# A change to a kernel

A Trainium2 kernel in raw Bass for eight cores. Each change is traced through the code before it is run; then its result is given, and at the end why.

## The inputs

From the reference program:

~~~python
kernel_name = 'mk_flamingo_gated_d2_seqx_r4_b06db5'
~~~

The reference program's inputs, by name, type and shape, before any split over the cores:

~~~text
x: float32 [16, 128, 256]
ctx_1024: float32 [16, 128, 256]
g_xattn: float32 [2]
g_ffn: float32 [2]
L0_xattn_W_Q: float32 [256, 1024]
L0_xattn_W_K: float32 [256, 1024]
L0_xattn_W_V: float32 [256, 1024]
L0_xattn_W_O: float32 [1024, 256]
L0_ffn_gate_w: float32 [32, 256]
L0_ffn_gate_up_w: float32 [32, 256, 256]
L0_ffn_down_w: float32 [32, 256, 128]
L1_xattn_Wq: float32 [256, 256]
L1_xattn_bq: float32 [256]
L1_xattn_Wk: float32 [256, 256]
L1_xattn_bk: float32 [256]
L1_xattn_Wv: float32 [256, 256]
L1_xattn_bv: float32 [256]
L1_ffn_router_w: float32 [4, 256]
L1_ffn_rn_g: float32 [256]
L1_ffn_rn_b: float32 [256]
L1_ffn_w1: float32 [4, 256, 512]
L1_ffn_ln_g: float32 [4, 512]
L1_ffn_ln_b: float32 [4, 512]
L1_ffn_w2: float32 [4, 512, 256]
L1_ffn_on_g: float32 [256]
L1_ffn_on_b: float32 [256]
~~~

## The kernel

This version passes the check below. Parts that the changes do not touch are left out, as marked.

~~~python
import itertools
from contextlib import ExitStack
import concourse.bass as bass
from concourse import mybir
F32 = mybir.dt.float32
F32R = mybir.dt.float32r
ALU = mybir.AluOpType
ACT = mybir.ActivationFunctionType
AX_X = mybir.AxisListType.X
CORES = 8
P = 128
D = 256
KC = D // P
SEQS, SEQ = 16, 128
TILES = SEQS // CORES
TOK = TILES * SEQ
# ... lines 17 to 21 left out
UC = UH // 2
EXPERTS, TOPK, XD = 32, 8, 128
UP = KC * 2 * XD
EW = UP + D
PAIRS = EXPERTS // 2
RAW_SLOTS = 3
SPLIT_SLOTS = 8
WK_PARTS, WQ_PARTS = ((0, 1), (1, 2), (2, 4), (4, 6), (6, 8)), ((0, 2), (2, 4), (4, 6), (6, 8))
WQ_POOL = 2
H_SLOTS = 3
# ... lines 32 to 41 stand in the diff
UNITS_H = [(0, 0), (1, 0), (0, 1), (1, 1)] + [(e, t) for e in range(2, E1) for t in range(TILES)]
UNIT_NO = {unit: i for i, unit in enumerate(UNITS_H)}
NORMS = ([("A", 2)] + [(f"{n}{t}", 1) for n in "BC" for t in range(TILES)] + [("H00", 1), ("H10", 1), ("R", 2)]
         + [(f"H{e}{t}", 1) for e, t in UNITS_H[2:]] + [(f"O{t}", 1) for t in range(TILES)])
NORM_NO = {name: n for n, (name, _) in enumerate(NORMS)}
COLUMNS = [norm for norm in NORMS if norm[0] != "R"] + [("R", 2)]
NORM_AT = {name: sum(k for _, k in COLUMNS[:n]) for n, (name, _) in enumerate(COLUMNS)}
NORM_TILES = sum(k for _, k in NORMS)
NARROW = ("g", "gate", "router", "bq", "bk", "rn_g", "rn_b", "ln_g", "ln_b")
# ... lines 51 to 57 stand in the diff
    with ExitStack() as stack:
        half_lines = itertools.count()
        def sb(name, shape, dt=F32, where=stack):
            return where.enter_context(nc.sbuf_tensor(name, shape, dt))
        def pair(name, shape, where=stack):
            return [sb(f"{name}_hi", shape, F32R, where), sb(f"{name}_lo", shape, F32R, where)]
        def half_line(where=stack):
            where.enter_context(nc.sbuf_tensor(f"half_line{next(half_lines)}", [P, 16], F32))
        def bank(name):
            return stack.enter_context(nc.psum_tensor(name, [P, 512], F32))
        def sems(names):
            return [stack.enter_context(nc.semaphore(n)) for n in names.split()]
        x = sb("x", [P, TILES, D])
        xn = sb("xn", [P, TILES, D])
# ... lines 72 to 74 left out
        xbT = pair("xbT", [P, KC, TOK])
# ... lines 76 to 82 left out
        half_line()
        ckT, cmT = sb("ckT", [P, KC, TOK]), sb("cmT", [P, KC, TOK])
        bq_wide = sb("bq_wide", [P, KC, P])
# ... lines 86 to 94 stand in the diff
        dstats, dmv = sb("dstats", [P, TILES, 6]), sb("dmv", [P, TILES, 2])
        eps_h, cmean = sb("eps_h", [P, TILES]), sb("cmean", [P, TILES])
        ones, warm = sb("ones", [P, P]), sb("warm", [P, 2])
        small = sb("small", [P, sum(SMALL.values())])
        vec, at = {}, 0
        for n, size in SMALL.items():
            vec[n], at = small[:, at:at + size], at + size
        graw = vec["g"]
        gate_raw = vec["gate"].rearrange("p (k e) -> p k e", k=KC)
        router = vec["router"].rearrange("p (k e) -> p k e", k=KC)
        stats, mv = sb("stats", [P, NORM_TILES, 6]), sb("mv", [P, NORM_TILES, 2])
        ve, rstd, shift = (sb(n, [P, NORM_TILES]) for n in ("ve", "rstd", "shift"))
        neghalf = sb("neghalf", [P, TILES])
        neg, sums, rinv = (sb(n, [P, UNITS, UC, 2]) for n in ("neg", "sums", "rinv"))
# ... lines 109 to 115 stand in the diff
        dlog, dex, drest, dtop = (sb(n, [P, TILES, 8]) for n in ("dlog", "dex", "drest", "dtop"))
        dw = sb("dw", [P, TILES, E1])
        with ExitStack() as a:
            w = {n: sb(n, [P, CH, KC, P], F32, a) for n in ("wk", "wq")} | {"wv": sb("wv", [P, KC, HD], F32, a)}
            wo = sb("wo", [P, CH, D], F32, a)
            kT, qT = (sb(n, [P, CH, TOK], F32, a) for n in ("kT", "qT"))
# ... lines 122 to 136 left out
        with ExitStack() as d:
            wd_raw = {n: sb(f"{n}_raw", [P, E1, KC * H1], F32, d) for n in ("w1", "w2")}
            w1 = pair("w1", [P, E1, KC * H1], d)
            z = sb("z", [P, 2, TILES, H1], F32, d)
            a32 = sb("a32", [P, 4, 2, TOK], F32, d)
            oacc, xb, oz, out = (sb(n, [P, TILES, D], F32, d) for n in ("oacc", "xb", "oz", "outs"))
# ... lines 143 to 145 left out
        with ExitStack() as b:
# ... lines 147 to 150 left out
            hx = pair("hx", [P, H_SLOTS, TOK], b)
        with ExitStack() as over_moe:
            sb("under_raw", [P, RAW_SLOTS, 2, EW], F32, over_moe)
            under = SPLIT_SLOTS * EW - KC * HD
            sb("under_hi", [P, under], F32, over_moe)
            wq_hi = sb("wq_hi", [P, CH, KC, P], F32R, over_moe)
            sb("under_lo", [P, under], F32, over_moe)
# ... lines 158 to 164 stand in the diff
            xcT = sb("xcT", [P, KC, TOK], F32, c)
            cp, cpT, bqk = (sb(n, [P, TILES, P], F32, c) for n in ("cp", "cpT", "bqk"))
            stack.push(c.pop_all())
        ring = [bank(f"ring{n}") for n in range(2)]
        sc = [bank(f"sc{n}") for n in range(4)]
        py = [bank(f"py{n}") for n in range(2)]
        x_in, wo_in, ak_in, av_in, aq_in, small_in, rows_in, w1_in, w2_in, out_done = sems(
            "x_in wo_in ak_in av_in aq_in small_in rows_in w1_in w2_in out_done")
        ctx_in, wv_in = sems("ctx_in0 ctx_in1"), sems("wv_in0 wv_in1")
        wk_in, wq_in = (sems(" ".join(f"{n}_in{c}" for c, _ in parts)) for n, parts in (("wk", WK_PARTS), ("wq", WQ_PARTS)))
        moe_in = sems(" ".join(f"moe_in{n}" for n in range(RAW_SLOTS)))
        const_done, tg_done, job_done, warm_done = sems("const_done tg_done job_done warm_done")
        st_done, mv_done, ve_done, rstd_done, shift_done, xn_done = sems("st_done mv_done ve_done rstd_done shift_done xn_done")
        ctx_hi, ctx_lo, xa_turned, xa_hi, wv_high, wv_split, wo_high, wo_split, c_hi, c_lo = sems(
            "ctx_high ctx_split xa_turned xa_hi wv_high wv_split wo_high wo_split c_high c_split")
        o_hi = sems("o_hi0 o_hi1 o_hi2 o_hi3")
        wq_high, wq_split = (sems(" ".join(f"{n}{c}" for c, _ in WQ_PARTS)) for n in ("wq_high", "wq_split"))
        kq_out, xa_out, s_done, neg_done, exp_done, rinv_done, vs_done, pv_done, o_out, o_done, xa_upd = sems(
            "kq_out xa_out s_done neg_done exp_done rinv_done vs_done pv_done o_out o_done xa_upd")
        xb_turned, xb_hi, xb_lo, gate_hi, gate_lo, blog_done, bsilu_done, b_step, share_done = sems(
            "xb_turned xb_hi xb_lo gate_hi gate_lo blog_done bsilu_done b_step share_done")
        whi_done, wlo_done, g_done, u_done, silu_done, h32_done, hhi_done, hlo_done, down_done = sems(
            "whi_done wlo_done g_done u_done silu_done h32_done hhi_done hlo_done down_done")
        y_done = sems("y_done0 y_done1")
        ckm_out, cv_done, cv_out, bq_done, xc_out, cs_done, cneg_done, cexp_done, cinv_done, cm_done, bv_done, cp_out, cu_done, xc_upd = sems(
# ... lines 190 to 211 stand in the diff
            return slice(t * P, t * P + P)
        def attended_bank(u):
            return sc[0] if u == UNITS - 1 else py[0]
        def second_bank(e, t):
            return sc[0][:, 0:D] if (e, t) == (E1 - 1, 1) else py[e % 2][:, t * D:t * D + D]
        def hidden_bank(i):
            return sc[(i + 2) % 4]
        def h_bank(e):
            return sc[2 + e % 2][:, TOK:2 * TOK]
        def down_bank(e, t):
# ... lines 222 to 228 stand in the diff
            for name, parts, sem in (("wk", WK_PARTS, wk_in), ("wq", WQ_PARTS, wq_in)):
                for n, ((c0, c1), landed) in enumerate(zip(parts, sem)):
                    sp.dma_start(w[name][:, c0:c1, :, :], dram[f"{name}{n}"]).then_inc(landed, 16)
# ... lines 232 to 242 left out
            for p in range(PAIRS):
# ... lines 244 to 248 left out
                if p in W1_AFTER:
                    e = W1_AFTER.index(p)
                    sp.dma_start(wd_raw["w1"][:, e, :], dram["w1"][e, :, :]).then_inc(w1_in, 16)
            for e in range(E1):
                sp.dma_start(wd_raw["w2"][:, e, :], dram["w2"][e, :, :]).then_inc(w2_in, 16)
            for t in range(TILES):
                sp.wait_ge(out_ready, t + 1)
# ... lines 256 to 258 left out
        def _(pool):
            pool.memset(ones[:, :], 1.0).then_inc(const_done, 1)
# ... lines 261 to 267 stand in the diff
                pool.wait_ge(ve_done, NORM_NO[name] + 1)
                n, k = NORM_AT[name], dict(NORMS)[name]
                pool.tensor_tensor(rstd[:, n:n + k], ve[:, n:n + k], neghalf[:, 0:k], ALU.pow).then_inc(rstd_done, 1)
            def weights_lo(e):
                pool.wait_ge(whi_done, e + 1)
                s = e % SPLIT_SLOTS
                if e == SPLIT_SLOTS - 3:
                    pool.wait_ge(job_done, done_value("V3"))
                pool.tensor_tensor(moe[1][:, s, :], moe_raw[:, e // 2 % RAW_SLOTS, e % 2, :], moe[0][:, s, :].bitcast(F32),
                                   ALU.subtract).then_inc(wlo_done, 1)
            def dense_lo(e):
                pool.wait_ge(wd_hi, e + 1)
                pool.tensor_tensor(w1[1][:, e, :], wd_raw["w1"][:, e, :], w1[0][:, e, :].bitcast(F32), ALU.subtract).then_inc(wd_lo, 1)
# ... lines 281 to 285 left out
            for half in range(2):
                pool.wait_ge(wv_high, half + 1)
                for k in range(KC):
                    at = (slice(None), k, slice(half * 512, half * 512 + 512))
                    pool.tensor_tensor(wv[1][at], w["wv"][at], wv[0][at].bitcast(F32), ALU.subtract).then_inc(wv_split, 1)
            for c in range(0, CH, 2):
                pool.wait_ge(wo_high, c // UC + 1)
                at = (slice(None), slice(c, c + 2))
                pool.tensor_tensor(wo_parts[1][at], wo[at], wo_parts[0][at].bitcast(F32), ALU.subtract).then_inc(wo_split, 1)
            for n, name in enumerate(("ak", "av")):
                pool.wait_ge(c_hi, n + 1)
                parts = (ak, av)[n]
                pool.tensor_tensor(parts[1][:, :, :], cw[name][:, :, :], parts[0][:, :, :].bitcast(F32), ALU.subtract).then_inc(c_lo, 1)
            for t in range(TILES):
# ... lines 300 to 302 left out
                pool.wait_ge(xn_done, NORM_AT[f"B{t}"] + 1)
            for e in range(2 * TILES, EXPERTS):
# ... lines 305 to 320 stand in the diff
                act.dma_start(ctxT[:, k, :], dram[f"ctxT{k}"]).then_inc(ctx_in[k], 16)
            def weights_hi(e):
# ... lines 323 to 325 left out
                act.activation(moe[0][:, e % SPLIT_SLOTS, :], moe_raw[:, e // 2 % RAW_SLOTS, e % 2, :], ACT.Copy).then_inc(whi_done, 1)
            def exps(u, halves=range(2)):
                b, c0 = unit(u)
                act.wait_ge(neg_done, u + 1)
                for j in halves:
                    for c in range(UC):
                        ins = act.activation(probs[:, b, 2 * (c0 + c) + j, :], sc[2 * (u % 2) + j][:, at_tile(c)], ACT.Exp,
                                             bias=neg[:, u, c, j:j + 1], accum_out=sums[:, u, c, j:j + 1])
# ... lines 334 to 347 left out
            def attended_hi(u):
                b, c0 = unit(u)
                act.wait_ge(pv_done, u + 1)
                act.activation(oT_parts[0][:, c0:c0 + UC, at_tile(b)], attended_bank(u)[:, :].rearrange("p (c n) -> p c n", c=UC),
                               ACT.Copy).then_inc(o_hi[u], 1)
            def c_weights_hi(parts, name, landed):
                act.wait_ge(landed, 16)
                act.activation(parts[0][:, :, :], cw[name][:, :, :], ACT.Copy).then_inc(c_hi, 1)
# ... lines 356 to 360 left out
            act.activation(xaT[0][:, :, :], sc[0][:, :].rearrange("p (k n) -> p k n", k=KC), ACT.Copy).then_inc(xa_hi, 1)
# ... lines 362 to 365 left out
            queries_out(0)
            queries_out(1)
# ... lines 368 to 374 stand in the diff
            c_weights_hi(ak, "ak", ak_in)
            exps(1)
# ... lines 377 to 388 left out
            act.activation(vec["bv"], vec["bv"], ACT.Copy, scale=tg[:, 1:2]).then_inc(bv_done, 1)
# ... lines 390 to 409 left out
            for e in range(EXPERTS):
# ... lines 411 to 413 left out
                act.activation(silu[:, e % 2, :], sc[e % 2][:, 0:TOK], ACT.Silu).then_inc(silu_done, 1)
                if e == 0:
                    weights_hi(SPLIT_SLOTS - 2)
                    act.wait_ge(blog_done, 1)
                    act.activation(below[:, :, :], blog[:, :, :], ACT.Silu).then_inc(bsilu_done, 1)
                    act.activation(above[:, :, :], blog[:, :, :], ACT.Silu, scale=minus_one[:, 0:1]).then_inc(bsilu_done, 1)
                if e == 1:
                    weights_hi(SPLIT_SLOTS - 1)
                if e >= 2 and e + SPLIT_SLOTS - 2 < EXPERTS:
# ... lines 423 to 426 left out
                act.activation(hx[0][:, e % H_SLOTS, :], h_bank(e), ACT.Copy).then_inc(hhi_done, 1)
                if 0 <= e - DENSE_FROM < E1:
# ... lines 429 to 435 stand in the diff
                    act.activation(w2[0][:, n, :], wd_raw["w2"][:, n, :], ACT.Copy).then_inc(w2_hi, 1)
            act.activation(warm[:, 1:2], neghalf[:, 0:1], ACT.Exp).then_inc(warm_done, 1)
            def x_c(t):
                act.wait_ge(job_done, done_value(f"XC{t}"))
                act.activation(xcT[:, :, at_tile(t)], bank_of(f"XC{t}")[:, 0:D].rearrange("p (k n) -> p k n", k=KC),
                               ACT.Copy).then_inc(xc_out, 1)
# ... lines 442 to 445 left out
            def c_turned(t):
                act.wait_ge(job_done, done_value(f"CP{t}"))
                act.activation(cpT[:, t, :], bank_of(f"CP{t}")[:, 0:P], ACT.Copy).then_inc(cp_out, 1)
            def fold(n):
                act.activation(vec[n], vec[n], ACT.Copy, scale=tg[:, 3:4]).then_inc(fold_done, 1)
# ... lines 451 to 462 left out
            def normalise(i):
                e, t = UNITS_H[i]
                at = NORM_AT[f"H{e}{t}"]
# ... lines 466 to 468 left out
                act.activation(z[:, e % 2, t, :], hidden_bank(i)[:, :], ACT.Identity, scale=rstd[:, at:at + 1],
                               bias=shift[:, at:at + 1]).then_inc(z_done, 1)
            def relu(e):
                for h in range(2):
                    name, n = f"Z{e}{h}", 2 * e + h
                    act.wait_ge(job_done, done_value(name))
                    if n >= 4:
                        act.wait_ge(ax_lo, n - 3)
                    for c in range(2):
                        k = e * HC1 + 2 * h + c
                        act.activation(a32[:, n % 4, c, :], bank_of(name)[:, c * TOK:c * TOK + TOK], ACT.Relu,
                                       scale=vec["ln_g"][:, k:k + 1], bias=vec["ln_b"][:, k:k + 1]).then_inc(a32_done, 1)
            for i in range(2 * TILES):
                normalise(i)
            act.wait_ge(dlog_done, 1)
            act.activation(dex[:, :, 0:E1], dlog[:, :, 0:E1], ACT.Exp).then_inc(dex_done, 1)
# ... lines 485 to 487 left out
            normalise(5)
            relu(2)
# ... lines 490 to 495 stand in the diff
                n, k = NORM_AT[name], dict(NORMS)[name]
                for t in range(k):
                    if ready is not None:
                        dve.wait_ge(*ready(t))
                    dve.bn_stats(stats[:, n + t, :], src(t)).then_inc(st_done, 1)
            def reduced(name, eps=EPS_LN):
                n, k = NORM_AT[name], dict(NORMS)[name]
                for t in range(k):
                    dve.wait_ge(st_done, n + t + 1)
                    dve.bn_aggr(mv[:, n + t, :], stats[:, n + t, :]).then_inc(mv_done, 1)
                dve.wait_ge(mv_done, n + k)
                dve.tensor_scalar(ve[:, n:n + k], mv[:, n:n + k, 1], eps, None, ALU.add).then_inc(ve_done, 1)
            def moments(name, src, ready=None):
                measured(name, src, ready)
                reduced(name)
# ... lines 511 to 530 left out
            dve.tensor_tensor(xaT[1][:, :, :], sc[0][:, :].rearrange("p (k n) -> p k n", k=KC), xaT[0][:, :, :].bitcast(F32),
                              ALU.subtract).then_inc(xa_out, 1)
# ... lines 533 to 537 left out
            for half in range(2):
                dve.wait_ge(wv_in[half], 16)
                at = (slice(None), slice(None), slice(half * 512, half * 512 + 512))
                dve.tensor_copy(wv[0][at], w["wv"][at]).then_inc(wv_high, 1)
            def small_weights():
                dve.wait_ge(small_in, 16)
                for n, by in enumerate(("rn_g", "rn_b")):
                    dve.tensor_tensor(rscaled[:, :, n, :], router, vec[by].unsqueeze(2).broadcast_to([P, KC, E1]), ALU.mult
                                      ).then_inc(rscaled_done, 1)
# ... lines 547 to 555 stand in the diff
                at = (slice(None), slice(half * UC, half * UC + UC))
                dve.tensor_copy(wo_parts[0][at], wo[at]).then_inc(wo_high, 1)
            def minus_max(u):
                dve.wait_ge(s_done, u + 1)
                for j in range(2):
                    ins = dve.tensor_reduce(neg[:, u, :, j], sc[2 * (u % 2) + j][:, :].rearrange("p (c n) -> p c n", c=UC), AX_X,
                                            ALU.max, negate=True)
                ins.then_inc(neg_done, 1)
            def scale_values(u):
                b, c0 = unit(u)
                dve.wait_ge(exp_done, u + 1)
                dve.reciprocal(rinv[:, u, :, :], sums[:, u, :, :]).then_inc(rinv_done, 1)
                dve.wait_ge(rinv_done, u + 1)
                dve.wait_ge(job_done, done_value(f"V{u}"))
                at = slice(c0 * P, (c0 + UC) * P)
# ... lines 571 to 573 left out
            def attended_out(u):
                b, c0 = unit(u)
                at = (slice(None), slice(c0, c0 + UC), at_tile(b))
                values = attended_bank(u)[:, :].rearrange("p (c n) -> p c n", c=UC)
                dve.wait_ge(o_hi[u], 1)
                dve.tensor_tensor(oT_parts[1][at], values, oT_parts[0][at].bitcast(F32), ALU.subtract).then_inc(o_out, 1)
            def add_attention(b):
                dve.wait_ge(o_done, b + 1)
                dve.scalar_tensor_tensor(x[:, b, :], py[1][:, b * D:b * D + D], tg[:, 0:1], x[:, b, :],
                                         ALU.mult, ALU.add).then_inc(xa_upd, 1)
# ... lines 584 to 586 left out
            def x_b_lo(t):
                x_lo("XB", py[0][:, t * D:t * D + D].rearrange("p (k n) -> p k n", k=KC), t, xb_hi, xb_lo, xbT)
            minus_max(0)
            small_weights()
            out_weights_hi(0)
            minus_max(1)
            scale_values(0)
# ... lines 594 to 600 stand in the diff
            dve.wait_ge(aq_in, 16)
            for k in range(KC):
                dve.bn_stats(astats[:, k, :], aq[:, k, :]).then_inc(ast_done, 1)
            for k in range(KC):
                dve.wait_ge(ast_done, k + 1)
                dve.bn_aggr(amv[:, k, :], astats[:, k, :]).then_inc(amv_done, 1)
# ... lines 607 to 609 left out
            for k in range(KC):
                dve.tensor_scalar(aq[:, k, :], aq[:, k, :], amv[:, k, 0:1], None, ALU.subtract).then_inc(aq_centred, 1)
# ... lines 612 to 614 left out
            attended_out(2)
            x_b(0)
            attended_out(3)
# ... lines 618 to 625 stand in the diff
                                     vec["bv"].unsqueeze(1).broadcast_to([P, TILES, D]), ALU.mult, ALU.add).then_inc(cv_out, 1)
            dve.wait_ge(cv_out, 1)
            for t in range(TILES):
                dve.bn_stats(vstats[:, t, :], cv[:, t, 0:D]).then_inc(vst_done, 1)
            x_b_lo(1)
            def values_mean():
                for t in range(TILES):
                    dve.wait_ge(vst_done, t + 1)
                    dve.bn_aggr(vmv[:, t, :], vstats[:, t, :]).then_inc(vmv_done, 1)
            def values_centred(t):
                dve.wait_ge(vmv_done, TILES)
                dve.tensor_scalar(cv[:, t, 0:D], cv[:, t, 0:D], vmv[:, t, 0:1], None, ALU.subtract).then_inc(cv_centred, 1)
# ... lines 638 to 640 left out
            def step(ins, sem=b_step):
                steps[0] += 1
                ins.then_inc(sem, 1)
                dve.wait_ge(sem, steps[0])
            def over(a, n):
# ... lines 646 to 654 stand in the diff
                step(dve.scalar_tensor_tensor(bex, below[:, :, :], -1.0, above[:, :, :], ALU.mult, ALU.mult))
                for t in range(TILES):
                    ins = dve.max(btop[:, t, :], bex[:, t, :])
                step(ins)
                for t in range(TILES):
                    ins = dve.match_replace(brest[:, t, :], btop[:, t, :], bex[:, t, :], -1.0)
                step(ins)
# ... lines 662 to 664 left out
            def shares():
                step(dve.scalar_tensor_tensor(chosen, brest[:, :, :], 0.0, bex, ALU.is_lt, ALU.mult))
                dve.scalar_tensor_tensor(share[:, :, :], chosen, tg[:, 2:3], over(binv, EXPERTS), ALU.mult, ALU.mult).then_inc(share_done, 1)
                dve.wait_ge(share_done, 1)
            def add_expert(e, t):
                dve.wait_ge(down_done, TILES * e + (t + 1 if e == EXPERTS - 1 else TILES))
# ... lines 671 to 701 left out
            def centred_c(t):
                dve.tensor_scalar(xn[:, t, :], x[:, t, :], mv[:, NORM_AT[f"C{t}"], 0:1], None, ALU.subtract).then_inc(xc_centred, 1)
# ... lines 704 to 753 left out
            add_expert(EXPERTS - 1, 0)
            measured_c(0)
            reduced("C0")
            add_expert(EXPERTS - 3, 1)
            add_expert(EXPERTS - 2, 1)
            scores_c(0)
            add_expert(EXPERTS - 1, 1)
# ... lines 761 to 769 stand in the diff
            mean_c(0)
            over_sum_c(1)
# ... lines 772 to 784 left out
            hidden_measured(3)
            hidden_shift(2)
# ... lines 787 to 801 stand in the diff
            step(ins, d_step)
            step(dve.memset(dtop[:, :, 2:8], -5.0), d_step)
            for t in range(TILES):
                ins = dve.match_replace(drest[:, t, :], dtop[:, t, :], dex[:, t, :], -1.0)
            step(ins, d_step)
            step(dve.tensor_reduce(dz[:, :], dex[:, :, 0:E1], AX_X, ALU.add), d_step)
            step(dve.tensor_reduce(dtop2[:, :], dtop[:, :, 0:2], AX_X, ALU.add), d_step)
# ... lines 809 to 812 left out
            def add_second(e, tiles=range(TILES)):
                for t in tiles:
                    dve.wait_ge(second_done, 2 * e + (t + 1 if e == E1 - 1 else 2))
# ... lines 816 to 820 left out
                    else:
                        ins = dve.scalar_tensor_tensor(oacc[:, t, :], y, dw[:, t, e:e + 1], oacc[:, t, :], ALU.mult, ALU.add)
                    ins.then_inc(oacc_done, 1)
            def hidden_split(e):
                for n in (2 * e, 2 * e + 1):
                    s = n % 4
                    dve.wait_ge(a32_done, 2 * n + 2)
                    if n >= 4:
                        dve.wait_ge(second_done, n - 3)
                    dve.tensor_copy(ax[0][:, s, :, :], a32[:, s, :, :]).then_inc(ax_hi, 1)
                    dve.wait_ge(ax_hi, n + 1)
                    dve.tensor_tensor(ax[1][:, s, :, :], a32[:, s, :, :], ax[0][:, s, :, :].bitcast(F32), ALU.subtract).then_inc(ax_lo, 1)
# ... lines 833 to 839 left out
            hidden_split(1)
# ... lines 841 to 844 left out
            hidden_reduced(7)
            add_second(0)
# ... lines 847 to 867 stand in the diff
            last_moments(0)
            centred(0)
# ... lines 870 to 874 left out
        def _(pe):
            def turn(name):
                n = job_no[name]
                if n >= 2:
                    pe.wait_ge(*taken[RING_JOBS[n - 2]])
                return bank_of(name)
            def product32(out, stationary, moving, chunks):
                for k in range(chunks):
                    ins = pe.matmul(out, stationary(k), moving(k), start=k == 0, stop=k == chunks - 1)
                return ins
            def product(out, stationary, moving, chunks):
                for k in range(chunks):
# ... lines 887 to 892 stand in the diff
                    pe.matmul(sc[bank][:, 0:P], ones[:, :], ones[:, :], start=True, stop=True)
            def transposed(name, src, t):
                out = turn(name)
                for k in range(KC):
                    ins = pe.transpose(out[:, at_tile(k)], src[:, t, k * P:k * P + P], ident[:, :])
                ins.then_inc(job_done, 1)
            pe.wait_ge(const_done, 1)
# ... lines 900 to 999 left out
            ins.then_inc(job_done, 1)
# ... lines 1001 to 1003 left out
            pe.wait_ge(c_lo, 2)
            pe.wait_ge(exp_done, UNITS)
# ... lines 1006 to 1021 stand in the diff
                if c == 0:
                    pe.wait_ge(aq_centred, KC)
                    pe.wait_ge(ckm_out, KC)
                ins = product32(sc[3][:, c * TOK:c * TOK + TOK], lambda k: aq[:, k, c * P:c * P + P], lambda k: ckT[:, k, :], KC)
# ... lines 1026 to 1031 left out
            def gate_up(e):
                pe.wait_ge(wlo_done, e + 1)
                s = e % SPLIT_SLOTS
                for half, out, sem in ((0, sc[e % 2], g_done), (1, sc[2 + e % 2], u_done)):
# ... lines 1036 to 1043 left out
                    product(out[:, 0:TOK], lambda p, k: moe[p][:, s, (2 * k + half) * XD:(2 * k + half) * XD + XD],
                            lambda q, k: xbT[q][:, k, :], KC).then_inc(sem, 1)
# ... lines 1046 to 1055 left out
            def down(e):
                s = e % SPLIT_SLOTS
                pe.wait_ge(hlo_done, e + 1)
                if e >= 4:
# ... lines 1060 to 1066 stand in the diff
                    if e == EXPERTS - 1 and t:
                        for done in y_done:
                            pe.wait_ge(done, e - 2)
                    product(down_bank(e, t), lambda p, _: hx[p][:, e % H_SLOTS, at_tile(t)],
                            lambda q, _: moe[q][:, s, UP:EW], 1).then_inc(down_done, 1)
            for e in range(EXPERTS):
# ... lines 1073 to 1078 left out
            pe.wait_ge(silu_done, EXPERTS - 1)
            for t in range(TILES):
                product32(sc[0][:, (t + 1) * P:(t + 2) * P], lambda k: bq_wide[:, k, :], lambda k: ckT[:, k, at_tile(t)], KC).then_inc(bq_keys, 1)
# ... lines 1082 to 1085 left out
            def c_scores(t):
                pe.wait_ge(ckm_out, KC + 1)
                pe.wait_ge(xc_out, t + 1)
                product32(sc[t][:, 0:P], lambda k: xcT[:, k, at_tile(t)], lambda k: cmT[:, k, at_tile(t)], KC).then_inc(cs_done, 1)
            def c_turned(t):
                out = turn(f"CP{t}")
                pe.wait_ge(cexp_done, t + 1)
                pe.transpose(out[:, 0:P], cp[:, t, :], ident[:, :]).then_inc(job_done, 1)
            def c_values(t):
                pe.wait_ge(cp_out, t + 1)
                pe.wait_ge(cv_centred, TILES + 1)
                pe.matmul(py[t][:, 0:D + 1], cpT[:, t, :], cv[:, t, 0:D + 1], start=True, stop=True).then_inc(cu_done, 1)
            def x_d(t):
                pe.wait_ge(xc_upd, t + 1)
                transposed(f"XD{t}", xn, t)
            keep_warm(1)
# ... lines 1102 to 1108 stand in the diff
            c_scores(1)
            x_d(0)
            keep_warm(1)
            c_turned(1)
            def hidden_part(i, k):
                e, t = UNITS_H[i]
# ... lines 1115 to 1120 stand in the diff
                    ins = pe.matmul(hidden_bank(i)[:, :], xdT[p][:, k, at_tile(t)], w1[q][:, e, k * H1:k * H1 + H1],
                                    start=k == 0 and n == 0, stop=k == KC - 1 and n == 2)
                if k == KC - 1:
                    ins.then_inc(hid_done, 1)
# ... lines 1125 to 1127 left out
            def turned(e):
                for h in range(2):
                    out = turn(f"Z{e}{h}")
                    for t in range(TILES):
                        pe.wait_ge(z_done, UNIT_NO[e, t] + 1)
                        for c in range(2):
                            at = (2 * h + c) * P
                            ins = pe.transpose(out[:, c * TOK + t * P:c * TOK + t * P + P], z[:, e % 2, t, at:at + P], ident[:, :])
                    ins.then_inc(job_done, 1)
            def second(e):
                if e >= 2:
                    pe.wait_ge(oacc_done, TILES * (e - 1))
                if e == 1:
                    pe.wait_ge(dlogits_done, TILES)
                for c in range(HC1):
                    n = 2 * e + c // 2
                    if c % 2 == 0:
                        pe.wait_ge(ax_lo, n + 1)
                    if c == 0:
                        pe.wait_ge(w2_lo, e + 1)
                    for t in range(TILES):
                        for k, (p, q) in enumerate(PASSES):
                            ins = pe.matmul(second_bank(e, t), ax[p][:, n % 4, c % 2, at_tile(t)], w2[q][:, e, c * D:c * D + D],
                                            start=c == 0 and t == 0 and k == 0, stop=c == HC1 - 1 and k == len(PASSES) - 1,
                                            skip_group_check=True)
                    if c % 2:
                        ins.then_inc(second_done, 1)
# ... lines 1155 to 1166 stand in the diff
            hidden_part(0, 1)
            x_d(1)
            for i in range(1, 2 * TILES):
                hidden(i)
# ... lines 1171 to 1177 stand in the diff
            hidden(5)
            turned(1)
# ... lines 1180 to 1225 left out
    for core in range(CORES):
# ... lines 1227 to 1236 left out
~~~

## The check

Each version is built for the chip and then run in the instruction-level simulator with its race detector on. The run must end, and the outputs must be finite and agree with the reference within bounds. A version can fail by a data race, a semaphore race, a deadlock, NaN or inf, wrong values, a read of memory that it has not written, or a refusal by the build. The simulator fills memory that was never written with NaN and refuses most reads of bytes that still belong to an earlier tile. The race detector takes semaphore waits and drains, with what follows from them, as order. Queue order serves between TensorE's matmuls and transposes, except in the row-tile case below; on another engine it does not order a compute instruction's write after an earlier compute instruction's read, whatever the distance. It also counts as data races, when nothing orders them, two engines on one PSUM bank and 32-partition quadrant, reads included; two matmuls from different row tiles of one tiling mode into one bank and quadrant; and two Pool instructions in which different Q7 cores both read or both write the same 16 partitions, the cores being counted from each operand's start partition. A wait on an engine's compute instruction covers its earlier compute instructions. Most reads of SBUF or PSUM bytes last written under another tensor's name are refused, padding included.

## Change 1, to the kernel above

~~~diff
--- before.py
+++ after.py
@@ -32,10 +32,10 @@
 XA_AT = CH - 4
 DENSE_FROM = 22
 SECOND_FROM = 27
+THIRD_AFTER = ("H00", "H01", "H11")
 W1_AFTER = (6, 8, 10, 12)
 E1, H1 = 4, 512
 HC1 = H1 // P
-E2S = E1 - 1
 EPS_LN = 1e-5
 EPS_GATE = 1e-8
 PASSES = ((0, 0), (0, 1), (1, 0))
@@ -51,7 +51,7 @@
 SMALL = {"g": 4, "gate": KC * EXPERTS, "router": KC * E1, "bq": KC, "bk": KC, "rn_g": KC, "rn_b": KC,
          "ln_g": E1 * HC1, "ln_b": E1 * HC1, "bv": D, "on_g": D, "on_b": D}
 RING_JOBS = ([f"K{i}" for i in range(CH // 2)] + [f"Q{i}" for i in range(CH // 2)] + [f"V{n}" for n in range(4)]
-             + ["CK", "RS", "LG"]
+             + ["CK", "LG"]
              + ["XC0", "CP0", "XC1", "XD0", "CP1", "XD1"]
              + [f"Z{e}{h}" for e in range(E1) for h in range(2)])
 def program(nc, dram):
@@ -86,9 +86,11 @@
         cv = sb("cv", [P, TILES, D + 16])
         ident = sb("ident", [P, P])
         tg = sb("tg", [P, 4])
-        gate = pair("gate", [P, KC, EXPERTS])
+        gate = sb("gate", [P, KC, 2, EXPERTS], F32R)
         rscaled, rsums = sb("rscaled", [P, KC, 2, E1]), sb("rsums", [P, E1])
-        rg = pair("rg", [P, KC, E1])
+        rg = sb("rg", [P, KC, 2, E1], F32R)
+        blogits, rlogits = sb("blogits", [P, TILES, EXPERTS]), sb("rlogits", [P, TILES, E1])
+        sb("spare_line", [P, 24])
         dlogits = sb("dlogits", [P, TILES, E1])
         astats, amv = sb("astats", [P, KC, 6]), sb("amv", [P, KC, 2])
         vstats, vmv = sb("vstats", [P, TILES, 6]), sb("vmv", [P, TILES, 2])
@@ -109,7 +111,7 @@
         bneg, btotal, binv = (sb(n, [P, TILES]) for n in ("bneg", "btotal", "binv"))
         blog, brest, share = (sb(n, [P, TILES, EXPERTS]) for n in ("blog", "brest", "share"))
         below, above = (sb(n, [P, TILES, EXPERTS]) for n in ("below", "above"))
-        minus_one = sb("minus_one", [P, 1])
+        minus_one, eps_ln, root = sb("minus_one", [P, 1]), sb("eps_ln", [P, 1]), sb("root", [P, TILES])
         btop = sb("btop", [P, TILES, TOPK])
         cneg, csums, cinv = (sb(n, [P, TILES]) for n in ("cneg", "csums", "cinv"))
         dneg, dz, dtop2, dden, dinv = (sb(n, [P, TILES]) for n in ("dneg", "dz", "dtop2", "dden", "dinv"))
@@ -158,7 +160,7 @@
             wv_hi = sb("wv_hi", [P, KC, HD], F32R, over_moe)
         wq, wv = [wq_hi, wq_lo], [wv_hi, wv_lo]
         with ExitStack() as c:
-            w2 = pair("w2", [P, E2S, HC1 * D], c)
+            w2 = pair("w2", [P, E1, HC1 * D], c)
             half_line(c)
             xdT = pair("xdT", [P, KC, TOK], c)
             ax = pair("ax", [P, 4, 2, TOK], c)
@@ -190,22 +192,22 @@
             "ckm_out cv_done cv_out bq_done xc_out cs_done cneg_done cexp_done cinv_done cm_done bv_done cp_out cu_done xc_upd")
         ast_done, amv_done, aq_centred, vst_done, vmv_done, cv_centred, xc_centred, cscaled_done, cmean_done, bq_keys, bqk_out, dst_done, dmv_done, eps_done = sems(
             "ast_done amv_done aq_centred vst_done vmv_done cv_centred xc_centred cscaled_done cmean_done bq_keys bqk_out dst_done dmv_done eps_done")
-        wd_hi, wd_lo, xd_hi, xd_lo, rscaled_done, rg_hi, rg_lo, rsum_done, logits_done, dlogits_done, dlog_done, dex_done, d_step = sems(
-            "wd_hi wd_lo xd_hi xd_lo rscaled_done rg_hi rg_lo rsum_done logits_done dlogits_done dlog_done dex_done d_step")
-        w2_hi, w2_lo, ax_hi, ax_lo, hid_done, z_done, a32_done, second_done, oacc_done, fold_done, oz_done, xb_done, out_ready = sems(
-            "w2_high w2_split ax_high ax_split hid_done z_done a32_done second_done oacc_done fold_done oz_done xb_done out_ready")
+        wd_hi, wd_lo, xd_hi, xd_lo, rscaled_done, rg_hi, rg_lo, rsums_done, rsum_done, logits_done, rlogits_done, dlogits_done, dlog_done, dex_done, d_step = sems(
+            "wd_hi wd_lo xd_hi xd_lo rscaled_done rg_hi rg_lo rsums_done rsum_done logits_done rlogits_done dlogits_done dlog_done dex_done d_step")
+        w2_hi, w2_lo, ax_hi, ax_lo, hid_done, z_done, a32_done, second_done, oacc_done, fold_done, oz_done, xb_done, root_done, rroot_done, out_ready = sems(
+            "w2_high w2_split ax_high ax_split hid_done z_done a32_done second_done oacc_done fold_done oz_done xb_done root_done rroot_done out_ready")
         job_no = {name: n for n, name in enumerate(RING_JOBS)}
-        routed = ring[job_no["LG"] % 2]
-        bex, chosen = (routed[:, n * TILES * EXPERTS:(n + 1) * TILES * EXPERTS].rearrange("p (t e) -> p t e", e=EXPERTS) for n in (1, 2))
+        routed = ring[(job_no["LG"] + 1) % 2]
+        bex, chosen = (routed[:, n * TILES * EXPERTS:(n + 1) * TILES * EXPERTS].rearrange("p (t e) -> p t e", e=EXPERTS) for n in (2, 3))
         taken = {f"K{i}": (kq_out, i + 1) for i in range(CH // 2)} | {f"Q{i}": (kq_out, CH // 2 + i + 1) for i in range(CH // 2)}
         taken |= {f"V{n}": (vs_done, n + 1) for n in range(4)}
-        taken |= {"CK": (ckm_out, KC), "RS": (rsum_done, 1), "LG": (blog_done, 1)}
+        taken |= {"CK": (ckm_out, KC), "LG": (blog_done, 1)}
         for t in range(TILES):
             taken |= {f"XC{t}": (xc_out, t + 1), f"CP{t}": (cp_out, t + 1),
                       f"XD{t}": (xd_lo, t + 1)}
         taken |= {f"Z{e}{h}": (a32_done, 4 * e + 2 * h + 2) for e in range(E1) for h in range(2)}
         def bank_of(name):
-            return ring[job_no[name] % 2]
+            return ring[(job_no[name] + 1) % 2]
         def done_value(name):
             return job_no[name] + 1
         def at_tile(t):
@@ -222,7 +224,7 @@
             return (*py, *ring)[(e + t * (e == EXPERTS - 1)) % 4][:, t * D:t * D + D]
         def unit(u):
             return u * UH // HEADS, u * UC % CH
-        CONSTS = 5
+        CONSTS = 6
         block = stack.enter_context(nc.Block())
         @block.sync
         def _(sp):
@@ -261,7 +263,8 @@
             pool.memset(ident[:, :], 0.0).then_inc(const_done, 1)
             pool.memset(neghalf[:, :], -0.5).then_inc(const_done, 1)
             pool.memset(minus_one[:, :], -1.0).then_inc(const_done, 1)
-            pool.wait_ge(const_done, 4)
+            pool.memset(eps_ln[:, :], EPS_LN).then_inc(const_done, 1)
+            pool.wait_ge(const_done, 5)
             pool.affine_select(out=ident[:, :], in_=ident[:, :], compare_op=ALU.not_equal, fill=1.0, base=0,
                                pattern=[[-1, P]], channel_multiplier=1).then_inc(const_done, 1)
             def rsqrt(name):
@@ -305,16 +308,22 @@
                 weights_lo(e)
             for e in range(E1):
                 dense_lo(e)
-            def second_lo(e):
+            def second_lo(e, quarter=None):
                 pool.wait_ge(w2_hi, e + 1)
-                pool.tensor_tensor(w2[1][:, e, :], wd_raw["w2"][:, e, :], w2[0][:, e, :].bitcast(F32), ALU.subtract).then_inc(w2_lo, 1)
+                n = HC1 * D // 4
+                at = slice(None) if quarter is None else slice(quarter * n, quarter * n + n)
+                pool.tensor_tensor(w2[1][:, e, at], wd_raw["w2"][:, e, at], w2[0][:, e, at].bitcast(F32), ALU.subtract).then_inc(w2_lo, 1)
             pool.wait_ge(down_done, TILES * (EXPERTS - SPLIT_SLOTS + 3))
             second_lo(0)
-            for name, _ in NORMS[NORM_NO["C0"]:]:
+            for name, _ in NORMS[NORM_NO["C0"]:NORM_NO["O0"]]:
                 rsqrt(name)
                 if name == "C1":
+                    pool.wait_ge(xc_centred, TILES)
                     second_lo(1)
                     second_lo(2)
+                    second_lo(3, 0)
+                if name in THIRD_AFTER:
+                    second_lo(3, THIRD_AFTER.index(name) + 1)
         @block.scalar
         def _(act):
             for k in range(KC):
@@ -368,7 +377,7 @@
             act.wait_ge(small_in, 16)
             act.activation(tg[:, :], graw, ACT.Tanh).then_inc(tg_done, 1)
             act.wait_ge(tg_done, 1)
-            act.activation(gate[0][:, :, :], gate_raw, ACT.Copy).then_inc(gate_hi, 1)
+            act.activation(gate[:, :, 0, :], gate_raw, ACT.Copy).then_inc(gate_hi, 1)
             queries_out(2)
             queries_out(3)
             exps(0)
@@ -429,7 +438,7 @@
                     n = e - DENSE_FROM
                     act.wait_ge(w1_in, 16 * E1)
                     act.activation(w1[0][:, n, :], wd_raw["w1"][:, n, :], ACT.Copy).then_inc(wd_hi, 1)
-                if 0 <= e - SECOND_FROM < E2S:
+                if 0 <= e - SECOND_FROM < E1:
                     n = e - SECOND_FROM
                     act.wait_ge(w2_in, 16 * E1)
                     act.wait_ge(wlo_done, EXPERTS)
@@ -490,6 +499,13 @@
             normalise(6)
             normalise(7)
             relu(3)
+            def last_root(t):
+                n = NORM_AT[f"O{t}"]
+                act.wait_ge(mv_done, n + 1)
+                act.activation(root[:, t:t + 1], mv[:, n, 1:2], ACT.Sqrt, bias=eps_ln[:, 0:1]).then_inc(root_done, 1)
+            act.activation(warm[:, 1:2], ones[:, 0:1], ACT.Sqrt).then_inc(warm_done, 1)
+            for t in range(TILES):
+                last_root(t)
         @block.vector
         def _(dve):
             def measured(name, src, ready=None):
@@ -547,9 +563,9 @@
                 dve.tensor_scalar(bq_wide[:, :, :], vec["bq"].unsqueeze(2).broadcast_to([P, KC, P]), D ** -0.5, None, ALU.mult
                                   ).then_inc(bq_done, 1)
                 dve.wait_ge(rscaled_done, 2)
-                dve.tensor_copy(rg[0][:, :, :], rscaled[:, :, 0, :]).then_inc(rg_hi, 1)
+                dve.tensor_copy(rg[:, :, 0, :], rscaled[:, :, 0, :]).then_inc(rg_hi, 1)
                 dve.wait_ge(rg_hi, 1)
-                dve.tensor_tensor(rg[1][:, :, :], rscaled[:, :, 0, :], rg[0][:, :, :].bitcast(F32), ALU.subtract).then_inc(rg_lo, 1)
+                dve.tensor_tensor(rg[:, :, 1, :], rscaled[:, :, 0, :], rg[:, :, 0, :].bitcast(F32), ALU.subtract).then_inc(rg_lo, 1)
             def out_weights_hi(half):
                 dve.wait_ge(wo_in, 16)
                 dve.wait_ge(job_done, done_value(f"K{CH // 2 - 1}"))
@@ -594,7 +610,7 @@
             out_weights_hi(1)
             minus_max(2)
             dve.wait_ge(gate_hi, 1)
-            dve.tensor_tensor(gate[1][:, :, :], gate_raw, gate[0][:, :, :].bitcast(F32), ALU.subtract).then_inc(gate_lo, 1)
+            dve.tensor_tensor(gate[:, :, 1, :], gate_raw, gate[:, :, 0, :].bitcast(F32), ALU.subtract).then_inc(gate_lo, 1)
             scale_values(1)
             attended_out(0)
             minus_max(3)
@@ -618,8 +634,6 @@
             x_b_lo(0)
             add_attention(1)
             x_b(1)
-            dve.wait_ge(job_done, done_value("RS"))
-            dve.tensor_copy(rsums[:, :], bank_of("RS")[:, 0:E1]).then_inc(rsum_done, 1)
             dve.wait_ge(cv_done, 1)
             dve.wait_ge(bv_done, 1)
             dve.scalar_tensor_tensor(cv[:, :, 0:D], sc[1][:, :].rearrange("p (t n) -> p t n", t=TILES), tg[:, 1:2],
@@ -646,9 +660,10 @@
                 return a[:, :].unsqueeze(2).broadcast_to([P, TILES, n])
             def routing():
                 dve.wait_ge(job_done, done_value("LG"))
-                logits = bank_of("LG")[:, 0:TILES * EXPERTS].rearrange("p (t e) -> p t e", e=EXPERTS)
-                step(dve.tensor_reduce(bneg[:, :], logits, AX_X, ALU.max, negate=True))
-                dve.scalar_tensor_tensor(blog[:, :, :], logits, -1.0, over(bneg, EXPERTS), ALU.add, ALU.add).then_inc(blog_done, 1)
+                halves_of = bank_of("LG")[:, 0:2 * TILES * EXPERTS].rearrange("p (t h e) -> p t e h", h=2, e=EXPERTS)
+                step(dve.tensor_reduce(blogits[:, :, :], halves_of, AX_X, ALU.add))
+                step(dve.tensor_reduce(bneg[:, :], blogits[:, :, :], AX_X, ALU.max, negate=True))
+                dve.scalar_tensor_tensor(blog[:, :, :], blogits[:, :, :], -1.0, over(bneg, EXPERTS), ALU.add, ALU.add).then_inc(blog_done, 1)
             def largest():
                 dve.wait_ge(bsilu_done, 2)
                 step(dve.reciprocal(above[:, :, :], above[:, :, :]))
@@ -761,9 +776,11 @@
             measured_c(1)
             reduced("C1")
             centred_c(0)
+            centred_c(1)
             over_sum_c(0)
+            dve.wait_ge(rsums_done, 1)
+            dve.tensor_copy(rsums[:, :], sc[3][:, TOK:TOK + E1]).then_inc(rsum_done, 1)
             add_c(0)
-            centred_c(1)
             scores_c(1)
             x_d_lo(0)
             moments_d(0)
@@ -787,15 +804,22 @@
             hidden_reduced(3)
             dve.wait_ge(rstd_done, NORM_NO["R"] + 1)
             dve.wait_ge(logits_done, 1)
+            dve.tensor_reduce(rlogits[:, :, :], py[1][:, 0:2 * TILES * E1].rearrange("p (t h e) -> p t e h", h=2, e=E1), AX_X, ALU.add
+                              ).then_inc(rlogits_done, 1)
+            dve.wait_ge(rlogits_done, 1)
             dve.wait_ge(rsum_done, 1)
             for t in range(TILES):
-                dve.scalar_tensor_tensor(dlogits[:, t, :], py[1][:, t * E1:t * E1 + E1], rstd[:, r + t:r + t + 1],
+                dve.scalar_tensor_tensor(dlogits[:, t, :], rlogits[:, t, :], rstd[:, r + t:r + t + 1],
                                          rsums[:, :], ALU.mult, ALU.add).then_inc(dlogits_done, 1)
             hidden_shift(3)
             dve.wait_ge(dlogits_done, TILES)
             steps[0] = 1
             step(dve.tensor_reduce(dneg[:, :], dlogits[:, :, :], AX_X, ALU.max, negate=True), d_step)
             dve.tensor_tensor(dlog[:, :, 0:E1], dlogits[:, :, :], over(dneg, E1), ALU.add).then_inc(dlog_done, 1)
+            dve.wait_ge(fold_done, 2)
+            dve.wait_ge(cmean_done, TILES)
+            for t in range(TILES):
+                dve.scalar_tensor_tensor(xb[:, t, :], xn[:, t, :], cmean[:, t:t + 1], vec["on_b"], ALU.add, ALU.add).then_inc(xb_done, 1)
             dve.wait_ge(dex_done, 1)
             for t in range(TILES):
                 ins = dve.max(dtop[:, t, :], dex[:, t, :])
@@ -847,21 +871,24 @@
             hidden_shift(7)
             hidden_split(2)
             add_second(1)
-            dve.wait_ge(fold_done, 2)
-            dve.wait_ge(cmean_done, TILES)
-            for t in range(TILES):
-                dve.scalar_tensor_tensor(xb[:, t, :], xn[:, t, :], cmean[:, t:t + 1], vec["on_b"], ALU.add, ALU.add).then_inc(xb_done, 1)
+            hidden_split(3)
             add_second(2)
             def last_moments(t):
                 add_second(E1 - 1, (t,))
-                moments(f"O{t}", lambda _: oacc[:, t, :], lambda _: (oacc_done, TILES * (E1 - 1) + t + 1))
+                measured(f"O{t}", lambda _: oacc[:, t, :], lambda _: (oacc_done, TILES * (E1 - 1) + t + 1))
+                n = NORM_AT[f"O{t}"]
+                dve.wait_ge(st_done, n + 1)
+                dve.bn_aggr(mv[:, n, :], stats[:, n, :]).then_inc(mv_done, 1)
+                dve.wait_ge(mv_done, n + 1)
             def centred(t):
                 n = NORM_AT[f"O{t}"]
                 dve.scalar_tensor_tensor(oz[:, t, :], oacc[:, t, :], mv[:, n, 0:1], vec["on_g"],
                                          ALU.subtract, ALU.mult).then_inc(oz_done, 1)
             def finished(t):
                 n = NORM_AT[f"O{t}"]
-                dve.wait_ge(rstd_done, NORM_NO[f"O{t}"] + 1)
+                dve.wait_ge(root_done, t + 1)
+                dve.reciprocal(rstd[:, n:n + 1], root[:, t:t + 1]).then_inc(rroot_done, 1)
+                dve.wait_ge(rroot_done, t + 1)
                 dve.wait_ge(oz_done, t + 1)
                 dve.wait_ge(xb_done, t + 1)
                 dve.scalar_tensor_tensor(out[:, t, :], oz[:, t, :], rstd[:, n:n + 1], xb[:, t, :], ALU.mult, ALU.add).then_inc(out_ready, 1)
@@ -887,6 +914,11 @@
                     for n, (p, q) in enumerate(PASSES):
                         ins = pe.matmul(out, stationary(p, k), moving(q, k), start=k == 0 and n == 0,
                                         stop=k == chunks - 1 and n == 2)
+                return ins
+            def both_halves(out, stationary, moving, n):
+                for k in range(KC):
+                    pe.matmul(out, stationary(0, k), moving[:, k, :, :], start=k == 0, stop=False, skip_group_check=True)
+                    ins = pe.matmul(out[:, 0:n], stationary(1, k), moving[:, k, 0, :], start=False, stop=k == KC - 1, skip_group_check=True)
                 return ins
             def keep_warm(n, bank=3):
                 for _ in range(n):
@@ -1006,16 +1038,12 @@
             for t in range(TILES):
                 ins = product(sc[1][:, t * D:t * D + D], lambda p, k: ctx[p][:, k, at_tile(t)], lambda q, k: av[q][:, k, :], KC)
             ins.then_inc(cv_done, 1)
-            out = turn("RS")
-            pe.wait_ge(rscaled_done, 2)
-            product32(out[:, 0:E1], lambda k: ones[:, :], lambda k: rscaled[:, k, 1, :], KC).then_inc(job_done, 1)
             def router_logits(t):
                 if t == 0:
                     turn("LG")
                     pe.wait_ge(gate_lo, 1)
                 pe.wait_ge(xb_lo, t + 1)
-                ins = product(bank_of("LG")[:, t * EXPERTS:t * EXPERTS + EXPERTS], lambda p, k: xbT[p][:, k, at_tile(t)],
-                              lambda q, k: gate[q][:, k, :], KC)
+                ins = both_halves(bank_of("LG")[:, 2 * t * EXPERTS:2 * (t + 1) * EXPERTS], lambda p, k: xbT[p][:, k, at_tile(t)], gate, EXPERTS)
                 if t == TILES - 1:
                     ins.then_inc(job_done, 1)
             def query_keys(c):
@@ -1060,7 +1088,7 @@
                     for done in y_done:
                         pe.wait_ge(done, e - 3)
                 elif e >= 2:
-                    pe.wait_ge(*taken["RS"])
+                    pe.wait_ge(*taken["CK"])
                     pe.wait_ge(*taken["LG"])
                     pe.wait_ge(share_done, 1)
                 for t in range(TILES):
@@ -1102,7 +1130,9 @@
             x_c(0)
             keep_warm(2)
             c_scores(0)
-            keep_warm(3)
+            pe.wait_ge(rscaled_done, 2)
+            product32(sc[3][:, TOK:TOK + E1], lambda k: ones[:, :], lambda k: rscaled[:, k, 1, :], KC).then_inc(rsums_done, 1)
+            keep_warm(4)
             c_turned(0)
             x_c(1)
             c_values(0)
@@ -1115,6 +1145,8 @@
                 if k == 0:
                     pe.wait_ge(xd_lo, t + 1)
                     pe.wait_ge(wd_lo, e + 1)
+                    if i == 1:
+                        pe.wait_ge(rsum_done, 1)
                     if i >= 4:
                         pe.wait_ge(z_done, i - 3)
                 for n, (p, q) in enumerate(PASSES):
@@ -1155,12 +1187,14 @@
             def second_last():
                 e = E1 - 1
                 pe.wait_ge(oacc_done, TILES * (e - 1))
+                pe.wait_ge(w2_lo, E1 + 3)
                 for t in range(TILES):
                     for c in range(HC1):
                         n = 2 * e + c // 2
-                        pe.wait_ge(a32_done, 2 * n + c % 2 + 1)
-                        ins = pe.matmul(second_bank(e, t), a32[:, n % 4, c % 2, at_tile(t)], wd_raw["w2"][:, e, c * D:c * D + D],
-                                        start=c == 0, stop=c == HC1 - 1)
+                        pe.wait_ge(ax_lo, n + 1)
+                        for k, (p, q) in enumerate(PASSES):
+                            ins = pe.matmul(second_bank(e, t), ax[p][:, n % 4, c % 2, at_tile(t)], w2[q][:, e, c * D:c * D + D],
+                                            start=c == 0 and k == 0, stop=c == HC1 - 1 and k == len(PASSES) - 1)
                     ins.then_inc(second_done, 1)
             hidden_part(0, 0)
             c_values(1)
@@ -1171,7 +1205,7 @@
             pe.wait_ge(rg_lo, 1)
             pe.wait_ge(cmean_done, TILES)
             for t in range(TILES):
-                ins = product(py[1][:, t * E1:t * E1 + E1], lambda p, k: xdT[p][:, k, at_tile(t)], lambda q, k: rg[q][:, k, :], KC)
+                ins = both_halves(py[1][:, 2 * t * E1:2 * (t + 1) * E1], lambda p, k: xdT[p][:, k, at_tile(t)], rg, E1)
             ins.then_inc(logits_done, 1)
             turned(0)
             hidden(4)
~~~

### Trace

1. Hunks in order.
- Constants: `THIRD_AFTER` is added and `E2S` removed.
- `RING_JOBS` loses "RS". `bank_of` and `routed` use `(job_no + 1) % 2`. `bex` and `chosen` move to n = 2, 3.
- `gate` and `rg` become single F32R tiles with a halves dim. `blogits`, `rlogits`, `spare_line`, `eps_ln` and `root` are new.
- `w2` grows from 3 to 4 experts. New semaphores are `rsums_done`, `rlogits_done`, `root_done` and `rroot_done`. `CONSTS` is 6.
- Pool: an `eps_ln` memset, `second_lo` in quarters, and `rsqrt` no longer run for O0 and O1.
- ACT: `gate[:, :, 0, :]`, a fourth `w2[0]`, and `last_root`.
- DVE: `rg` and `gate` halves, routing over `blogits`, the `rsums` copy moved to `sc[3][:, TOK:TOK + E1]`, `centred_c(1)` earlier, `rlogits`, `xb` earlier, `hidden_split(3)`, and reciprocals of `root`.
- PE: `both_halves`, RS removed from the ring, down(2) waiting on "CK", the row-sum product in `sc[3]`, `keep_warm(4)`, a wait on `rsum_done` at i == 1, and a three-pass `second_last`.

2. Ring parity. K, Q and V are 12 jobs, so CK = 12, LG = 13, XC0 = 14. The banks are CK (13 % 2) ring[1], LG ring[0], XC0 ring[1] and CP0 ring[0]. `turn("LG")` waits for job 11, V3 at `vs_done` 4, whose bank is 12 % 2 = 0, the same. `turn("XC0")` waits for CK. Does down(3), in ring[1], overwrite CK? `pe.wait_ge(*taken["CK"])` stands from e = 2 on, before it. `done_value("LG")` is 14, and the removed RS also removed one `job_done` increment. The count holds.

3. LG contents. For t = 0 the product writes columns 0:64, for t = 1 columns 64:128. `bex` is 128:192 and `chosen` 192:256, so nothing overlaps. In `both_halves`, the k = 0 matmul starts all 64 columns, the low part adds into 0:32, and k = 1 adds everywhere. Half 0 is hi·hi + lo·hi and half 1 is hi·lo, so the sum is the three `PASSES`. The t = 1 start clears bits but not data, as the Trainium skill's PSUM page states, and t = 0 is complete by then.

4. Routing. `halves_of` views (t h e) as t e h and reduces h into `blogits`, written and waited for by `step` before `bneg` reads it. `blog_done` follows the PSUM read. At most one PSUM tensor input per instruction keeps VectorE's rule.

5. `w2` overlay. Each half is now 4·1024·4 = 16384 bytes: hi at 0, lo at 16384 to 32768. If the raw tile leads, as `under_raw` suggests (18432 bytes), then split-hi slots of 3072 bytes follow it. `w2[1][3]` at 28672 to 32768 then touches slots 3 and 4, last used by experts 27 and 28. Its first quarter comes after `rsqrt("C1")`, which follows all the `add_expert` calls and so `down_done` 64. `second_lo(0)` at 16384 to 20480 reaches the raw tail and slot 0, whose last expert 24 is within `down_done` 54; `wlo_done` EXPERTS, awaited by ACT before `w2_hi`, covers Pool's raw reads. The lines naming the `moe` tiles are left out, so the offsets are inferred, but nothing opens here.

6. `w2_lo` counts. second_lo(0), (1) and (2) give 3, and the four quarters give 7 = `E1 + 3`. The quarters run after C1, H00, H01 and H11, all names in `NORMS` in that order. ACT reaches n = 3 at e = 30, so `w2_hi` gets to 4.

7. Tail. `hidden_split(3)` handles n = 6, 7, waits `a32_done` 14 and 16 and `second_done` 3 and 4, which second(1) brings. `second_last` waits `oacc_done` 4, from add_second(1), earlier on DVE. There is no cycle. `root` is written by ACT after `mv_done`, and `finished` waits on `root_done` and then `rroot_done`. `eps_ln` is set among the constants; whether ACT waits for them directly is not printed.

8. `xb` earlier. DVE waits `fold_done` 2 and `cmean_done` after giving `dlog_done`. The fold calls are not printed; no printed line places them after something DVE still owes. Left there.

9. The row-sum product. PE order is `c_scores(0)`, then `product32(sc[3][:, TOK:TOK + E1], ...).then_inc(rsums_done, 1)`, then `keep_warm(4)`, then `c_turned(0)`. `keep_warm(n, bank=3)` issues `pe.matmul(sc[bank][:, 0:P], ones[:, :], ones[:, :], start=True, stop=True)` with no wait: four full-height writes to `sc[3]` columns 0:128, right behind the row sums.

The reader is DVE: `dve.wait_ge(rsums_done, 1)` then `dve.tensor_copy(rsums[:, :], sc[3][:, TOK:TOK + E1])`. The columns 256:260 and 0:128 are disjoint, but the bank is one and all four quadrants are shared. The PSUM page says TensorE writes and VectorE reads of one bank and quadrant collide even at disjoint columns, and the check counts this as a data race.

10. Does anything order the copy against those four matmuls?
- PE does not wait on `rsum_done` before `keep_warm(4)`. Its only such wait is `if i == 1: pe.wait_ge(rsum_done, 1)`, at hidden unit 1, much later.
- DVE's wait is met by the second row-sum matmul, which says nothing of later matmuls. `c_turned(0)`'s `job_done` would cover them, but DVE's printed wait is not on it.
- Before the copy stand `centred_c(0)`, `centred_c(1)` and `over_sum_c(0)`. The last one's body is left out. By its name and `cinv_done` it needs the exponentials' sums, which follow `cs_done` from `c_scores(0)`, ahead of the row sums on PE. `add_c(0)`, which needs `cu_done`, comes after the copy.

So the pair is unordered on the printed lines. The later `keep_warm(1)` after `x_d(0)` is covered: `x_d(0)` waits `xc_upd` 1, given by add_c(0) behind the copy.

11. `rlogits` reads `py[1]` columns 0:16 after `logits_done`, and PE's second(1) into `py[1]` waits `dlogits_done`. The one in step 9 has no such guard.

12. Weighing. The counts, the ring renumbering and the overlay hold. The first fault expected is the DVE copy out of `sc[3]` against the four warm-up matmuls into the same bank: a missing order on any schedule, though it would be closed if the unseen `over_sum_c` waited on a later PE result. A data race is forecast.

Verdict before the run: it fails with a data race (chance of passing: 12 in 100).

### Result

The version failed with a data race.

~~~text
PsumBankConflict: PSUM bank conflict (core 0): DVE READ(sc3) and the earlier PE WRITE(sc3) both use PSUM bank 5, partitions 0-31, and nothing orders them: the earlier instruction is PE instruction #846 and engine DVE is only synchronized with PE instructions through #842.
Prior Instruction I-2637 :  PE Matmult out=[dt.float32@sc3_set:[[512, 128], [1, 128]]] in=[dt.float32@ones_set:[[128, 128], [1, 128]], dt.float32@ones_set:[[128, 128], [1, 128]]] start_tensor_calc=True stop_tensor_calc=True tile_size=(128, 128) tile_position=(0, 0) 
Current Instruction I-1299 : DVE TensorCopy wait:S[rsums_done]>=1 out=[dt.float32@rsums_set:[[4, 128], [1, 4]]] in=[dt.float32@sc3_set+256:[[512, 128], [1, 4]]]  update:S[rsum_done]++1
~~~

## Trying a fix

Steps 9 and 10 found it: the DVE copy of `sc3+256` is synchronized through PE #842, while warm-up write #846 from `keep_warm(4)` follows `rsums_done`. The warm-ups must precede the row sums; the signal then covers them. Making PE wait for `rsum_done` would idle it.

~~~diff
--- before.py
+++ after.py
@@ -1131,7 +1131,7 @@
             keep_warm(2)
             c_scores(0)
+            keep_warm(4)
             pe.wait_ge(rscaled_done, 2)
             product32(sc[3][:, TOK:TOK + E1], lambda k: ones[:, :], lambda k: rscaled[:, k, 1, :], KC).then_inc(rsums_done, 1)
-            keep_warm(4)
             c_turned(0)
             x_c(1)
~~~

The four warm-ups now precede the instruction that raises `rsums_done`, so DVE's wait covers them. The next `sc[3]` write, `keep_warm(1)` after `x_d(0)`, is likely held through `xc_upd` from `add_c(0)`, behind the copy; hidden unit 1 waits for `rsum_done`. No count or space changes. The remaining risk is a fault later in the run, in the overlay or the new tail, which this one hid. Chance of passing: 73 in 100.

The patched version passed the check.

The pass confirms the order of the row sums, the copy and the later writes to `sc[3]`; the patch itself moves one line. It was not run on a chip. This cures the fault: the four warm-ups stay, and no wait is added. It gives up only fillers between the row sums and `c_turned(0)`. "The warm-ups must precede the row sums" is too strong: a PE wait on `rsum_done` would also order the pair. The `xc_upd` argument guesses at left-out lines. No other place needs mending.

## Why change 1 failed

The deciding rule is in the Trainium skill's PSUM page and in the check: two engines in one bank and quadrant with nothing to order them conflict, whatever the columns. Before the change the row sums were the ring job "RS", in a bank that `keep_warm` with its default bank never writes, so `rsums` was copied clear of the fillers.

On a chip such an overlap raises `PSUM_COLLISION` and can return wrong data to the reader; whether the two meet in time here was not run.

The trace in hindsight. The forecast was right, by the right cause. Steps 9 and 10 decided it. Recounted, ring numbers 12, 13, 14, `w2_lo` 7 = `E1 + 3`, halves of 16384 bytes and slots of 3072 bytes agree with the printed lines.

Step 5 inferred the tile order and step 8 rested on unprinted fold calls; the patched version keeps both places, so its pass raises no objection. Step 10's doubt about `over_sum_c` is settled: it brings DVE no order past the row sums.

To carry over. When a product is put into a PSUM bank that later filler matmuls also write, check that the reader's wait covers those fillers, as it does when they are issued before the signal, or that they wait for the reader, or that they use another bank or other quadrants, since disjoint columns do not help. When the bank or the order moves, recheck which later writer must wait for the reader.
